# A change to a kernel

A Trainium2 kernel in raw Bass. Each change is traced through the code before it is run; then its result is given, and at the end why.

## The inputs

From the reference program:

~~~python
kernel_name = 'mk_seq_preln_d2_jaxref_r8_4c7b14'
~~~

The reference program's inputs, by name, type and shape:

~~~text
L0_attn_z: float32 [4, 1024, 128]
L0_attn_W_qkv: float32 [384, 128]
L0_ffn_w_gate: float32 [352, 128]
L0_ffn_w_up: float32 [352, 128]
L0_ffn_w_down: float32 [128, 352]
L1_attn_w_qkv: float32 [384, 128]
L1_attn_w_out: float32 [128, 128]
L1_attn_b_out: float32 [128]
L1_ffn_router_w: float32 [128, 8]
L1_ffn_w1: float32 [8, 128, 512]
L1_ffn_w2: float32 [8, 512, 128]
L1_ffn_bias: float32 [1, 1, 128]
~~~

## The kernel

This version passes the check below. Parts that the changes do not touch are left out, as marked.

~~~python
from contextlib import ExitStack
import numpy as np
import concourse.bass as bass
from concourse import mybir
F32 = mybir.dt.float32
BF16 = mybir.dt.bfloat16
I32 = mybir.dt.int32
U32 = mybir.dt.uint32
ALU = mybir.AluOpType
ACT = mybir.ActivationFunctionType
AX = mybir.AxisListType
B, N, D = 4, 1024, 128
H, DH = 16, 8
P = 128
TOK = B * N
T = TOK // P
TB = N // P
CH = 512
NCH = TOK // CH
TC = CH // P
HG = 4
G = B * H // HG
VH = DH + 1
VW = 32
# ... lines 25 to 31 left out
E = 8
F = 512
FE = F // P
CAP = TOK // E
SLOTS = 2 * E * CAP
ROW = D + 3
WHO = D + 2
EPS = 1e-5
EXP_BITS = 0x7F800000
HALF_MAGIC = 1.5 * 2.0 ** 22
# ... lines 42 to 48 stand in the diff
        self.engine, self.sem, self.n = engine, sem, 0
    def inc(self, instruction):
        self.n += 1
# ... lines 52 to 57 left out
class Program:
    def __init__(self, nc, ctx):
# ... lines 60 to 65 left out
        self.qs = nc.dram_tensor("q_parts", [PARTS, B * D, N], BF16, kind="Internal").ap()
        self.ks = nc.dram_tensor("k_parts", [PARTS, B * D, N], BF16, kind="Internal").ap()
        self.qr = nc.dram_tensor("q_rot_parts", [PARTS, B * D, N], BF16, kind="Internal").ap()
        self.kr = nc.dram_tensor("k_rot_parts", [PARTS, B * D, N], BF16, kind="Internal").ap()
        self.taken = nc.dram_tensor("tokens_taken", [SLOTS, ROW], F32, kind="Internal").ap()
        self.made = [nc.dram_tensor(f"tokens_made{k}", [TOK, D], F32, kind="Internal").ap() for k in range(2)]
class FfnWeights:
    def __init__(self, p, c):
        nc = p.nc
        def sb(name, shape):
            return c.enter_context(nc.sbuf_tensor(name, shape, F32))
# ... lines 77 to 89 left out
    def load(self, sp, w_gate, w_up, w_down):
        sp.dma_start(self.rawd[:, :], w_down).then_inc(self.s_w, 16)
        for k, w in enumerate((w_gate, w_up)):
            sp.dma_start(self.raw[:, 3 * k:3 * k + 2, :], w[0:2 * P, :].rearrange("(t q) d -> q t d", q=P)).then_inc(self.s_w, 16)
        sp.wait_ge(self.s_z, 2)
        for k, w in enumerate((w_gate, w_up)):
            sp.dma_start(self.raw[0:FC[2][1], 3 * k + 2, :], w[2 * P:I, :]).then_inc(self.s_w, 16)
# ... lines 97 to 131 left out
def load_phase(p, x, fw, w_gate, w_up, w_down):
    nc = p.nc
    with ExitStack() as c:
        s_x = [c.enter_context(nc.semaphore(f"batch_loaded{b}")) for b in range(B)]
# ... lines 136 to 138 left out
        def _(sp):
            xv = x.rearrange("b (t p) d -> p (b t) d", p=P)
            for b in range(B):
                sp.dma_start(p.X[:, b * TB:(b + 1) * TB, :], xv[:, b * TB:(b + 1) * TB, :]).then_inc(s_x[b], 16)
            fw.load(sp, w_gate, w_up, w_down)
        @block.vector
        def _(dve):
            for b in range(B):
# ... lines 147 to 149 left out
        def _(pool):
# ... lines 151 to 155 left out
            for m in (p.ident, p.identb):
                ch.inc(pool.affine_select(out=m[:, :], in_=m[:, :], compare_op=ALU.not_equal, fill=1.0,
                                          base=0, pattern=[[-1, P]], channel_multiplier=1))
            ch.inc(pool.affine_select(out=p.maskb[:, :], in_=p.maskb[:, :], compare_op=ALU.is_gt, fill=0.0,
# ... lines 160 to 179 left out
def project_phase(p, w_qkv, stacks, fw):
# ... lines 181 to 185 left out
    with ExitStack() as c:
        def sb(name, shape, dt=F32):
            return c.enter_context(nc.sbuf_tensor(tag + name, shape, dt))
        def sem(name):
            return c.enter_context(nc.semaphore(name))
# ... lines 191 to 207 left out
        U = len(units)
# ... lines 209 to 216 left out
        def _(pe):
# ... lines 218 to 221 left out
            def bank(u):
                if u >= 2:
                    pe.wait_ge(s_tk, u - 1)
                return psT[u % 2]
# ... lines 226 to 302 left out
        def _(pool):
# ... lines 304 to 309 left out
            pool.wait_ge(stacks.s_clear, stacks.CLEARS)
# ... lines 311 to 313 left out
        def _(sp):
# ... lines 315 to 319 left out
            for u, (ci, k) in enumerate(units):
# ... lines 321 to 324 left out
                if u >= AFTER:
                    if u == AFTER:
                        for i in range(STORES):
                            sp.wait_ge(s_st[i], 16 * len(range(i, u + 1, STORES)))
                        sp.wait_ge(stacks.s_clear, stacks.CLEARS)
                    for to, src, s_ld in first_group[:SHARE]:
                        sp.dma_start(to, src).then_inc(s_ld, 16)
                    del first_group[:SHARE]
            for i in range(STORES):
                sp.wait_ge(s_st[i], 16 * len(range(i, U, STORES)))
class Values:
# ... lines 336 to 341 left out
    def fill(self, pool, st, g):
        pool.tensor_copy(self.v[st][:, :, :, 0:DH], self.values[:, bass.ds(g, 1), :, :].rearrange(
            "p o t (h d) -> p (o t) h d", d=DH)).then_inc(self.s_v, 1)
class Plain(Values):
# ... lines 346 to 364 left out
    def top_copies(self, g):
        todo = []
# ... lines 367 to 379 left out
    def rest_copies(self, g):
        todo = []
# ... lines 382 to 392 left out
        for to, src in self.top_copies(g):
            sp.dma_start(to, src).then_inc(self.s_lt[g % self.SETS], 16)
    def load_rests(self, sp, g):
        for to, src in self.rest_copies(g):
            sp.dma_start(to, src).then_inc(self.s_lr[g % 2], 16)
class Rotary(Values):
    def __init__(self, p, c):
# ... lines 400 to 402 left out
        self.stacks = [[c.enter_context(nc.sbuf_tensor(f"rotary_stack{n}_{i}", [P, HG, N], BF16)) for i in range(2)]
                       for n in range(len(self.sources))]
        self.s_ld = [c.enter_context(nc.semaphore(f"stacks_loaded{i}")) for i in range(2)]
        self.CLEARS = 2 * (len(self.sources) + 1)
        self.LOAD = 16 * PARTS * len(self.sources)
# ... lines 408 to 412 left out
    def copies(self, st, g):
        todo = []
# ... lines 415 to 423 left out
    def load(self, sp, st, g):
        for dst, src in self.copies(st, g):
            sp.dma_start(dst, src).then_inc(self.s_ld[st], 16)
def softmax_phase(p, stacks, rotary, fw):
# ... lines 428 to 451 left out
    with ExitStack() as c:
        def sb(name, shape, dt=F32):
            return c.enter_context(nc.sbuf_tensor(name, shape, dt))
        def sem(name):
            return c.enter_context(nc.semaphore(name))
# ... lines 457 to 464 left out
        psM = [c.enter_context(nc.psum_tensor(f"psM{i}", [P, 2, CH], F32)) for i in range(2)]
        psO = c.enter_context(nc.psum_tensor("psO", [P, CH], F32))
        s_sh = sem("shift_loaded")
        s_s, s_e = sem("scores_made"), sem("exps_done")
# ... lines 469 to 478 left out
        def _(pe):
# ... lines 480 to 502 left out
            def two_scores(g, half, i):
                cq, j = half // TB, half % TB
                u0 = (g * HALVES + half) * HG + i
                for part, (q, k) in enumerate(((tq[g % 3], tk[g % 3]), (xq[g % 2], xk[g % 2]))):
                    for n in range(2):
# ... lines 508 to 514 left out
                        if part == 1:
                            ins.then_inc(s_s, 1)
            def av(g, half, part):
                n = g * HALVES + half
                cq, j = half // TB, half % TB
                if part == 0:
                    if half == 0:
                        pe.wait_ge(stacks.s_v, g + 1)
# ... lines 523 to 532 left out
            def tops_of(g):
                pe.wait_ge(stacks.s_lt[g % 3], stacks.TOP_LOAD * (g // 3 + 1))
            def exp_group(g):
                pe.wait_ge(stacks.s_lr[g % 2], stacks.REST_LOAD * (g // 2 + 1))
# ... lines 537 to 576 left out
        def _(act):
            def keep(g, cq):
                act.wait_ge(s_av, g * HALVES + (cq + 1) * TB)
                if cq == 0 and g >= 2:
                    act.wait_ge(s_m, use["merge", g - 2, 0] + 1)
                act.activation(O[g % 2][:, cq * CH:(cq + 1) * CH], psO[:, :], ACT.Copy).then_inc(s_ev, 1)
            for g in range(G):
                for half in range(HALVES):
# ... lines 585 to 587 left out
                    for i, h in enumerate(HEADS):
                        u = n * HG + i
                        act.wait_ge(s_s, u + 1)
# ... lines 591 to 598 left out
        def _(dve):
# ... lines 600 to 627 left out
            def merge(g):
                n = use["merge", g, 0]
                b, hg = g // HG, g % HG
                ps = psM[n % 2][:, :, :].rearrange("p e (x w) -> p (e x) w", w=VW)
# ... lines 632 to 634 left out
                dve.reciprocal(rd[:, :], ps[:, :, DH]).then_inc(s_mg, 1)
                dve.wait_ge(s_mg, 2 * g + 1)
                dve.tensor_tensor(y[:, :, :], ps[:, :, 0:DH], bc(rd[:, :], DH), ALU.mult).then_inc(s_r, 1)
# ... lines 638 to 651 left out
        def _(pool):
            rotary.clear(pool)
            for g in range(2, G):
                pool.wait_ge(s_av, (g - 1) * HALVES)
                stacks.fill(pool, g % 2, g)
        @block.sync
        def _(sp):
            stacks.load_tops(sp, 1)
            stacks.load_rests(sp, 1)
            stacks.load_tops(sp, 2)
            for g in range(G):
# ... lines 663 to 666 left out
                if g:
                    sp.wait_ge(s_s, g * UNITS)
                    if g + 1 < G:
                        stacks.load_rests(sp, g + 1)
                    if g + 2 < G:
                        stacks.load_tops(sp, g + 2)
# ... lines 673 to 694 left out
        kind, n, h = num
# ... lines 696 to 716 left out
def paced(tasks, banks, kept, patient=()):
    left, done, order = list(tasks), {}, []
    names = {t[0] for t in left}
    vector, bank, now = 0.0, [0.0] * banks, 0.0
    while left:
        best = None
        for t in left:
            label, kind, cost, needs, first = t
            if any(x in names and x not in done for x in needs):
                continue
            ready = max([first] + [done[x] for x in needs if x in done])
            if kind == "slot":
                at = max(ready, min(bank))
# ... lines 730 to 734 left out
            key = begin - (URGENT if label[0] == "m" and ready <= vector else 0.0) + (PATIENT if label in patient else 0.0)
            if best is None or key < best[0]:
                best = (key, begin, at, t)
        _, begin, at, t = best
        label, kind, cost, needs, first = t
        while kept and kept[0] <= begin:
            kept.pop(0)
# ... lines 742 to 744 left out
        if kind in ("slot", "vector"):
            vector = end
        if kind == "slot":
            bank[bank.index(min(bank))] = end + 0.5
        done[label] = end
        now = max(now, at)
# ... lines 751 to 758 stand in the diff
        tasks.append((("x", n, c), "slot", 0.7, [("round_x", n, c)], 0.0))
    for t in range(TB):
        tasks.append((("g", n, t), "slot", 0.5, [("x", n, t // TC)], 0.0))
    tasks.append((("silu", n), "other", 6.0, [("g", n, t) for t in range(TB)], 0.0))
    for t in range(TB):
        tasks.append((("u", n, t), "slot", 0.5, [("silu", n)], 0.0))
        if t % 2:
            tasks.append((("round_h", n, t // 2), "vector", 7.0, [("u", n, t), ("u", n, t - 1)], 0.0))
    for c in range(2):
        for t in range(c * TC, (c + 1) * TC):
            tasks.append((("h", n, t), "slot", 0.55, [("round_h", n, t // 2), ("d", n, c - 1)], 0.0))
        tasks.append((("d", n, c), "slot", 0.7, [("h", n, t) for t in range(c * TC, (c + 1) * TC)], 0.0))
        tasks.append((("stats", n, c), "vector", 1.2, [("d", n, c)], 0.0))
    tasks.append((("norm", n, "p"), "vector", 3.8, [("stats", n, 0), ("stats", n, 1)], 0.0))
    for c in range(2):
        tasks.append((("apply", n, "p", c), "vector", 1.4, [("norm", n, "p")], 0.0))
        tasks.append((("px", n, c), "slot", 0.7, [("apply", n, "p", c)], 0.0))
    earlier = []
    for c in range(2):
        for k in range(2):
            tasks.append((("a", n, c, k), "slot", 2.5, [("px", n, c)] + earlier, 0.0))
            tasks.append((("s", n, c, k), "slot", 3.0, [("a", n, c, k)], 0.0))
# ... lines 781 to 787 stand in the diff
    return [(("m", g, half), "slot", 0.9, [("m", g, half - 1), ("fy", g // HG - 1, half)], first) for half in range(2)]
def choice_tasks(b, first):
    tasks = []
    for c in range(2):
        tasks.append((("fy", b, c), "slot", 0.7, [("m", b * HG + HG - 1, c), ("fo", b, c - 1)], first))
        tasks.append((("fo", b, c), "slot", 0.7, [("fy", b, c)], first))
        tasks.append((("stats_out", b, c), "vector", 1.8, [("fo", b, c)], first))
    tasks.append((("norm", b, "r"), "vector", 3.8, [("stats_out", b, 0), ("stats_out", b, 1)], first))
    for c in range(2):
        tasks.append((("apply", b, "r", c), "vector", 1.4, [("norm", b, "r")], first))
    for c in range(2):
        tasks.append((("rt", b, c), "slot", 0.7, [("apply", b, "r", c), ("l", b, c - 1), ("fo", b, 1)], first))
        tasks.append((("l", b, c), "slot", 0.2, [("rt", b, c)], first))
    tasks.append((("top", b), "vector", 0.5, [("l", b, 0), ("l", b, 1)], first))
    tasks.append((("choice_exp", b), "other", 2.5, [("top", b)], first))
    tasks.append((("choose", b), "vector", 8.0, [("choice_exp", b)], first))
    tasks.append((("ps", b), "slot", 3.0, [("choose", b)], first))
    tasks.append((("send", b), "other", 0.5, [("ps", b)], first))
    return tasks
def late_phase(p, fw, stacks, s_sent, rotary, w_qkv, w_out, b_out, router):
    nc = p.nc
    seq = causal_order()
    sums = causal_sums(seq)
    U = len(seq)
    place = {s: i for i, s in enumerate(seq)}
    done = {x: i + 1 for i, (_, x) in enumerate(sorted(sums.items()))}
    SUMS = len(done)
    made = [place["den", d // TB, d % TB] for d in range(NDEN)]
# ... lines 816 to 834 stand in the diff
    for i, plan in enumerate(plans):
        n0 = len(bank_of)
        for _, label in plan:
# ... lines 838 to 844 stand in the diff
    by_act, kept_at, counts = set(), {}, {"dve": 0, "act": 0}
    for label, k in use.items():
        act_keeps = label[1] == 0 and label[0] in ("x", "g", "h", "px")
# ... lines 848 to 852 left out
    slot_label = list(use)
    lead_kept = {e: max(kept_at[x][1] for x in slot_label[:LEAD_SLOTS] if kept_at[x][0] == e) for e in ("act", "dve")}
    rows_at, units, hq_at = {}, [], {}
    for plan in plans:
        for _, label in plan:
            if label[0] == "round_x":
                rows_at["x", label[1], label[2]] = len(rows_at) + 1
            if label[0] == "apply" and label[2] != "f":
                rows_at["px" if label[2] == "p" else "rt", label[1], label[3]] = len(rows_at) + 1
# ... lines 862 to 866 left out
    with ExitStack() as c:
        def sb(name, shape, dt=F32):
            return c.enter_context(nc.sbuf_tensor(name, shape, dt))
        def sem(name):
            return c.enter_context(nc.semaphore(name))
        values = sb("late_values", [P, 2 * HG, TB, HG * DH])
        pr = [sb(f"cprobs{i}", [P, HG, 2, CH]) for i in range(2)]
        ex = [sb(f"exps{i}", [P, 2, CH], BF16) for i in range(EX)]
        O = [sb(f"rotary_sums{i}", [P, N]) for i in range(2)]
        den = sb("den", [P, G * NDEN])
# ... lines 877 to 886 left out
        rot, rot2 = area[:, 0:CH], area[:, CH:2 * CH]
        rest = area[:, 2 * CH:4 * CH].rearrange("p (b n) -> p b n", b=2)
        PART = PARTS * CH // 2
        part = [x.bitcast(BF16).rearrange("p (j n) -> p j n", j=PARTS) for x in (
            area[:, 4 * CH:4 * CH + PART], ht_area[:, 0:PART], ht_area[:, PART:2 * PART])]
        w = sb("l_w", [P, 5, D])
        y, yt = sb("l_y", [P, TB, D]), sb("l_yt", [P, CH])
        wo, bias, rw = sb("l_wo", [P, D]), sb("l_bias", [P, D]), sb("l_router", [P, E])
        means, stds = [sb(f"l_mv{i}", [P, TB, 2]) for i in range(2)], [sb(f"l_rstd{i}", [P, TB]) for i in range(2)]
        ve, tmp = sb("l_ve", [P, TB]), sb("l_tmp", [P, TB])
        rd = sb("l_rden", [P, NDEN])
        tri, ones = sb("r_tri", [P, P]), sb("r_ones", [P, P])
        ids_i, ids = sb("r_ids_i", [P, E], I32), sb("r_ids", [P, E])
        top, total = sb("r_top", [P, TB]), sb("r_total", [P, TB])
        lg, e = sb("r_logits", [P, TB, E]), sb("r_ex", [P, TB, E])
        best, which = sb("r_best", [P, TB, 8]), sb("r_which", [P, TB, 8], U32)
        whichf = sb("r_whichf", [P, 2, TB])
        hot, before = sb("r_hot", [P, 2, TB, E]), sb("r_before", [P, 2, TB, E])
        taken, pos, full = sb("r_taken", [P, 2, E]), sb("r_pos", [P, 2, TB]), sb("r_full", [P, 2, TB])
# ... lines 906 to 910 left out
        s_f, s_kd, s_ka = sem("banks_filled"), sem("banks_kept_by_dve"), sem("banks_kept_by_act")
# ... lines 912 to 917 left out
        s_s, s_e = sem("cscores_made"), sem("cexps_done")
# ... lines 919 to 922 left out
        def bank(label):
            return banks[bank_of[use[label]]]
        def wait_kept(engine, label):
            by, count = kept_at[label]
            engine.wait_ge(s_ka if by == "act" else s_kd, count)
        def wait_read(engine, label):
            engine.wait_ge(s_f, use[label] + 1)
# ... lines 930 to 932 left out
        def _(pe):
            def part_of(g, cq, j, h, out):
                a = first_column(cq, j)
                kr, qr = stacks.stacks[3][g % 2], stacks.stacks[2][g % 2]
# ... lines 937 to 943 left out
            def scores(g, u):
                n = g * U + u
                kind, x, y_ = seq[u]
                if n >= 3:
                    pe.wait_ge(s_e, n - 2)
                to = psS[n % 3]
                if kind == "den":
                    q, k = stacks.stacks[0][g % 2], stacks.stacks[1][g % 2]
                    for kh in range(2):
                        ins = pe.matmul(to[:, kh, :], q[:, x, y_ * P:(y_ + 1) * P], k[:, x, kh * CH:(kh + 1) * CH],
                                        start=True, stop=True)
                elif kind == "wide":
                    cq, halves = WIDE[x]
                    for half, pieces in enumerate(halves):
                        for j, col in pieces:
                            a = first_column(cq, j)
                            ins = part_of(g, cq, j, y_, to[:, half, col:col + CH - a])
                else:
                    for h in range(HG):
                        col = h % 2 * LONE
                        ins = part_of(g, x, TC * x + 2, h, to[:, h // 2, col:col + LONE])
                ins.then_inc(s_s, 1)
            def chunk_sum(g, kind, x, chunk):
                if kind == "wide":
                    cq, halves = WIDE[x]
                    parts = halves[chunk]
                    last = place[kind, x, HG - 1]
                else:
                    cq, parts, last = x, [(TC * x + 2, 0)], place[kind, x, 0]
                pe.wait_ge(s_e, g * U + last + 1)
                if (kind, x, chunk) == ("wide", 0, 0):
                    pe.wait_ge(stacks.s_v, g + 1)
                if chunk == 0 and kind == "wide" and x < 2 and (g or x):
                    pe.wait_ge(s_ev, g * 2 + x)
                for j, col in parts:
                    a = first_column(cq, j)
                    for h in range(HG):
                        rhs = pr[QUAD_ORDER.index((kind, x)) % 2][:, h, chunk, col:col + CH - a]
                        ins = pe.matmul(psO[VW * h:VW * h + VH, a:CH], v[g % 2][:, j, h, :], rhs,
                                        start=(j == 0), stop=(kind == "lone"), skip_group_check=True)
                ins.then_inc(s_av, 1)
            def fill(label):
# ... lines 986 to 988 left out
                to = bank(label)
                if earlier[use[label]] is not None:
                    wait_kept(pe, slot_label[earlier[use[label]]])
                if kind in ("x", "px", "rt"):
                    pe.wait_ge(s_rows, rows_at[label])
                    for i in range(TC):
                        t = label[2] * TC + i
                        rows = send[:, n % 2, t, 0:D] if kind == "rt" else xn[:, t, :]
# ... lines 997 to 1027 left out
                elif kind == "fy":
# ... lines 1029 to 1031 left out
                elif kind == "fo":
                    wait_kept(pe, ("fy", n, label[2]))
                    for i in range(TC):
                        ins = pe.matmul(to[:, i * P:(i + 1) * P], yt[:, i * P:(i + 1) * P], wo[:, :], start=True, stop=True)
                elif kind == "l":
                    wait_kept(pe, ("rt", n, label[2]))
                    for i in range(TC):
                        ins = pe.matmul(to[:, i * E:(i + 1) * E], yt[:, i * P:(i + 1) * P], rw[:, :], start=True, stop=True)
                else:
                    pe.wait_ge(s_hot, n + 1)
                    pe.wait_ge(s_c, 5)
                    flat = 2 * TB * E
                    pe.matmul(to[:, 0:flat], tri[:, :], hot[:, :, :, :].rearrange("p k t e -> p (k t e)"), start=True, stop=False)
                    ins = pe.matmul(to[:, 0:flat], ones[:, :], before[:, :, :, :].rearrange("p k t e -> p (k t e)"),
# ... lines 1046 to 1059 left out
            ins.then_inc(s_wt, 1)
            pe.wait_ge(s_wk, KEPT)
            for _, label in plans[0]:
# ... lines 1063 to 1088 stand in the diff
            def keep_weights():
                act.wait_ge(s_wt, 1)
                act.activation(wd[:, 0:2, :], banks[1][:, 0:2 * P].rearrange("p (c d) -> p c d", c=2), ACT.Copy).then_inc(s_wk, 1)
# ... lines 1092 to 1107 left out
            def work(label):
                kind, n = label[:2]
                if kind == "silu" and n:
                    wait_kept(act, ("g", n, TB - 1))
                    act.activation(gate[:, :, :], gate[:, :, :], ACT.Silu).then_inc(s_si, 1)
                elif kind == "choice_exp":
                    act.wait_ge(s_sub, n + 1)
                    act.activation(e[:, :, :], e[:, :, :], ACT.Exp).then_inc(s_ex, 1)
                elif label in by_act:
                    act.wait_ge(s_f, use[label] + 1)
                    if kind in ("x", "px"):
                        cc = label[2]
                        if kind == "px":
                            wait_read(act, ("u", n, cc * TC + TC - 1))
                        act.activation(xt[:, cc * CH:(cc + 1) * CH], bank(label), ACT.Copy).then_inc(s_ka, 1)
                    elif kind == "g":
                        act.activation(gate[:, label[2], :], bank(label)[:, 0:I], ACT.Silu).then_inc(s_ka, 1)
                    else:
                        t = label[2]
                        if t >= TC:
                            wait_read(act, ("d", n, t // TC - 1))
                        act.activation(ht[:, t % HTS, :, :], bank(label)[:, 0:3 * P].rearrange("p (c d) -> p c d", c=3),
                                       ACT.Copy).then_inc(s_ka, 1)
            def exps(g, u):
                kind, x, y_ = seq[u]
                n = g * U + u
                if kind == "den":
                    d = x * TB + y_
                    if g * NDEN + d >= EX:
                        act.wait_ge(s_e, made[(d - EX) % NDEN] + (g if d >= EX else g - 1) * U + 1)
                    act.wait_ge(s_s, n + 1)
                    at = g * NDEN + y_ * HG + x
                    act.activation(ex[y_ % EX][:, :, :], psS[n % 3][:, :, :], ACT.Exp, scale=SCALE,
                                   accum_out=den[:, at:at + 1]).then_inc(s_e, 1)
                    return
                quad = QUAD_ORDER.index((kind, x))
                older, other = QUAD_ORDER[quad - 2], g if quad >= 2 else g - 1
                if y_ == 0 and other >= 0:
                    act.wait_ge(s_av, other * SUMS + done[older[0], older[1], 1 if older[0] == "wide" else 0])
                act.wait_ge(s_s, n + 1)
                if kind == "wide":
                    act.activation(pr[quad % 2][:, y_, :, :], psS[n % 3][:, :, :], ACT.Exp, scale=SCALE).then_inc(s_e, 1)
                else:
                    act.activation(pr[quad % 2][:, :, 0, 0:LONE],
                                   psS[n % 3][:, :, :].rearrange("p b (h n) -> p (b h) n", n=LONE), ACT.Exp,
                                   scale=SCALE).then_inc(s_e, 1)
# ... lines 1154 to 1169 stand in the diff
            ch = Chain(dve, s_d)
            applied, rounded = [], []
            def norm(n, kind):
# ... lines 1173 to 1187 left out
            def apply(n, kind, cc):
# ... lines 1189 to 1220 left out
            def round_hidden(n, i):
                after_last_round()
                dve.wait_ge(s_kd, max(kept_at["u", n, 2 * i][1], kept_at["u", n, 2 * i + 1][1]))
# ... lines 1224 to 1227 left out
            def add_rows(n, cc, label):
                xs = p.X[:, n * TB + cc * TC:n * TB + (cc + 1) * TC, :].rearrange("p t d -> p (t d)")
                dve.tensor_tensor(xs, xs, bank(label), ALU.add).then_inc(s_kd, 1)
# ... lines 1231 to 1233 left out
            def two_parts(u, src, release):
# ... lines 1235 to 1243 left out
                else:
                    ins.then_inc(s_kd, 1)
                    dve.wait_ge(s_kd, release)
                dve.tensor_copy(at[:, 1, :], rest[:, u % 2, :]).then_inc(s_p1, 1)
            def plain_unit(label):
# ... lines 1249 to 1251 left out
                ch.link(dve.tensor_tensor(rot[:, :], bank(label), tab[:, 0, at:at + CH], ALU.mult))
                two_parts(unit_at[label], bank(label), kept_at[label][1])
            def turned_unit(label):
                n, cc, k = label[1:]
                at = cc * CH
                dve.tensor_tensor(rot2[:, :], bank(label), tab[:, 1, at:at + CH], ALU.mult).then_inc(s_kd, 1)
                dve.wait_ge(s_kd, kept_at[label][1])
                ch.link(dve.tensor_tensor(rot[:, :], rot[:, :], rot2[:, :], ALU.add))
                two_parts(unit_at[label], rot[:, :], None)
            def merge(label):
                g, half = label[1:]
                b, hg = g // HG, g % HG
                if half == 0:
                    dve.wait_ge(s_e, (g + 1) * U)
                    if g:
                        dve.wait_ge(s_kd, kept_at["m", g - 1, 1][1])
# ... lines 1268 to 1270 left out
                if b and hg == 0:
                    wait_read(dve, ("fy", b - 1, half))
# ... lines 1273 to 1275 left out
                src = bank(label).rearrange("p (t h w) -> p t h w", t=TC, w=VW)[:, :, :, 0:DH]
                to = y[:, half * TC:(half + 1) * TC, hg * HG * DH:(hg + 1) * HG * DH].rearrange("p t (h d) -> p t h d", d=DH)
                dve.tensor_tensor(to, src, r, ALU.mult).then_inc(s_kd, 1)
                if hg == HG - 1:
                    dve.wait_ge(s_kd, kept_at[label][1])
                    dve.engine_nop().then_inc(s_y, 1)
            def stats_out(b, cc):
                dve.wait_ge(s_kd, kept_at["fo", b, cc][1])
# ... lines 1284 to 1287 left out
            def shift_logits(b):
                dve.wait_ge(s_kd, kept_at["l", b, 1][1])
                ch.link(dve.tensor_reduce(top[:, :], lg[:, :, :], AX.X, ALU.max))
                dve.tensor_tensor(e[:, :, :], lg[:, :, :], bc(top[:, :], E), ALU.subtract).then_inc(s_sub, 1)
            def choose(b):
# ... lines 1293 to 1295 left out
                ch.link(dve.tensor_tensor(e[:, :, :], e[:, :, :], bc(total[:, :], E), ALU.mult))
# ... lines 1297 to 1305 left out
                for k in range(2):
                    ch.inc(dve.tensor_tensor(hot[:, k, :, :], ids[:, :].unsqueeze(1).broadcast_to([P, TB, E]),
                                             bc(whichf[:, k, :], E), ALU.is_equal))
# ... lines 1309 to 1316 left out
            def make_slots(label):
# ... lines 1318 to 1320 left out
                dve.tensor_tensor(flat, bank(label)[:, 0:2 * TB * E], flat, ALU.mult).then_inc(s_kd, 1)
                dve.wait_ge(s_kd, kept_at[label][1])
# ... lines 1323 to 1325 left out
                ch.link(dve.tensor_scalar(whichf[:, 1, :], whichf[:, 1, :], float(CAP), float(E * CAP), ALU.mult, ALU.add))
# ... lines 1327 to 1329 left out
            def work(label):
                kind, n = label[:2]
                if kind == "norm":
                    norm(n, label[2])
                elif kind == "apply":
                    apply(n, label[2], label[3])
# ... lines 1336 to 1339 left out
                elif kind == "stats":
                    dve.wait_ge(s_kd, kept_at["d", n, label[2]][1])
                    stats_of(n, label[2])
                elif kind == "stats_out":
                    stats_out(n, label[2])
# ... lines 1345 to 1350 left out
                elif kind == "ps":
                    make_slots(label)
                elif kind in SLOT_KINDS and label not in by_act:
                    dve.wait_ge(s_f, use[label] + 1)
                    cc = label[2]
                    if kind in ("x", "px"):
# ... lines 1357 to 1361 left out
                        dve.tensor_copy(xt[:, cc * CH:(cc + 1) * CH], bank(label)).then_inc(s_kd, 1)
                    elif kind == "g":
# ... lines 1364 to 1366 left out
                        dve.tensor_copy(gate[:, cc, :], bank(label)[:, 0:I]).then_inc(s_kd, 1)
                    elif kind == "u":
# ... lines 1369 to 1372 left out
                        dve.tensor_tensor(gate[:, cc, :], gate[:, cc, :], bank(label)[:, 0:I], ALU.mult).then_inc(s_kd, 1)
                    elif kind == "h":
                        if cc >= TC:
                            wait_read(dve, ("d", n, 0))
                        dve.tensor_copy(ht[:, cc % HTS, :, :], bank(label)[:, 0:3 * P].rearrange("p (c d) -> p c d", c=3)
                                        ).then_inc(s_kd, 1)
                    elif kind in ("d", "fo"):
# ... lines 1380 to 1384 left out
                    elif kind == "v":
                        if n >= 2:
                            dve.wait_ge(stacks.s_v, HG * (n - 1))
                        at = (n % 2) * HG
                        dve.tensor_copy(values[:, at:at + HG, cc * TC:(cc + 1) * TC, :].rearrange("p g t w -> p t g w"),
                                        bank(label).rearrange("p (t g w) -> p t g w", t=TC, g=HG)).then_inc(s_kd, 1)
                        if cc == 1:
                            dve.wait_ge(s_kd, kept_at[label][1])
                            dve.engine_nop().then_inc(s_vk, 1)
                    elif kind in ("fy", "rt"):
                        if kind == "fy" and (n or cc):
                            wait_read(dve, ("fo", n, 0) if cc else ("l", n - 1, 1))
                        if kind == "rt":
                            wait_read(dve, ("l", n, 0) if cc else ("fo", n, 1))
                        dve.tensor_copy(yt[:, :], bank(label)).then_inc(s_kd, 1)
                    else:
                        dve.tensor_copy(lg[:, cc * TC:(cc + 1) * TC, :].rearrange("p t e -> p (t e)"),
                                        bank(label)[:, 0:TC * E]).then_inc(s_kd, 1)
            def keep(g, cq):
                dve.wait_ge(s_av, g * SUMS + done["lone", cq, 0])
                if cq == 0 and g >= 2:
                    wait_read(dve, ("m", g - 2, 1))
                dve.tensor_copy(O[g % 2][:, cq * CH:(cq + 1) * CH], psO[:, :]).then_inc(s_ev, 1)
            dve.memset(psO[:, :], 0.0).then_inc(s_oz, 1)
            for to in banks:
# ... lines 1410 to 1430 stand in the diff
            zeros = send[:, :, :, :].rearrange("p b t d -> p (b t d)")
            pool.memset(zeros, 0.0).then_inc(s_zm, 1)
# ... lines 1433 to 1435 left out
            cc.link(pool.iota(ids_i[:, :], pattern=[[1, E]], base=0, channel_multiplier=0))
            cc.inc(pool.tensor_copy(ids[:, :], ids_i[:, :]))
            cc.inc(pool.affine_select(out=tri[:, :], in_=tri[:, :], compare_op=ALU.is_gt, fill=0.0,
# ... lines 1439 to 1450 left out
            def fill_values(g):
                n = g // HG
                pool.wait_ge(s_vk, n + 1)
                if g >= 2:
                    pool.wait_ge(s_av, (g - 1) * SUMS)
                pool.tensor_copy(v[g % 2][:, :, :, 0:DH], values[:, g % (2 * HG), :, :].rearrange(
                    "p t (h d) -> p t h d", d=DH)).then_inc(stacks.s_v, 1)
            def work(label):
                kind, n = label[:2]
                if kind in ("a", "s"):
                    u = unit_at[label]
                    pool.wait_ge(s_p1, u + 1)
                    pool.tensor_tensor(part[u % STORES][:, 2, :], rest[:, u % 2, :], part[u % STORES][:, 1, :],
                                       ALU.subtract).then_inc(s_p2, 1)
                elif kind == "load":
                    fill_values(n * HG)
                    if n == 0:
                        fill_values(1)
                elif kind == "send":
                    if n >= 2:
                        for k in range(2):
                            pool.wait_ge(s_sent[k][n % 2], 16 * TB * (n // 2))
                    pool.iota(send[:, n % 2, :, WHO].bitcast(I32), pattern=[[P, TB]], base=n * N,
                              channel_multiplier=1).then_inc(s_who, 1)
                    pool.wait_ge(s_who, n + 1)
                    pool.wait_ge(s_slot, n + 1)
                    for k in range(2):
                        for i in range(TB):
                            pool.indirect_dma_start(
                                p.taken[:, :], bass.IndirectOffsetOnAxis(ap=slots[:, k, n * TB + i:n * TB + i + 1], axis=0),
                                send[:, n % 2, i, :], None, bounds_check=SLOTS - 1, oob_is_err=False).then_inc(s_sent[k][n % 2], 16)
# ... lines 1482 to 1499 stand in the diff
            sp.dma_start(raw[:, 0:3, :], w_qkv.rearrange("(t p) d -> p t d", p=P)).then_inc(s_w, 16)
            sp.dma_start(raw[:, 3, :], w_out).then_inc(s_w, 16)
            sp.dma_start(bias[:, :], b_out.unsqueeze(0).broadcast_to([P, D])).then_inc(s_w, 16)
            sp.dma_start(rw[:, :], router).then_inc(s_w, 16)
# ... lines 1504 to 1506 left out
            def work(label):
                kind, n = label[:2]
                if kind in ("a", "s"):
                    cc, k = label[2:]
                    u = unit_at[label]
                    to = dst[k if kind == "a" else 2 + k]
                    sp.wait_ge(s_p2, u + 1)
                    sp.dma_start(to[:, n * D:(n + 1) * D, cc * CH:(cc + 1) * CH].rearrange("j p n -> p j n"),
                                 part[u % STORES]).then_inc(s_st[u % STORES], 16)
                elif kind == "load":
                    U1 = 8 * (n + 1)
                    for i in range(STORES):
                        sp.wait_ge(s_st[i], 16 * len(range(i, U1, STORES)))
                    if n == 0:
                        sp.wait_ge(stacks.s_clear, stacks.CLEARS)
                    else:
                        sp.wait_ge(s_s, (n * HG - 1) * U)
                    stacks.load(sp, n * HG % 2, n * HG)
                    if n == 0:
# ... lines 1526 to 1543 stand in the diff
    LOADS = E
    KEPT = 4
    SHARES = (1, 1, 2, 4)
    share = [i for i, n in enumerate(SHARES) for _ in range(n)]
    with ExitStack() as c:
        def sb(name, shape, dt=F32):
            return c.enter_context(nc.sbuf_tensor(name, shape, dt))
        def sem(name):
            return c.enter_context(nc.semaphore(name))
        a, w = sb("e_w1", [P, E, F]), sb("e_w2", [P, E, FE, D])
# ... lines 1554 to 1568 left out
        s_bk = [sem(f"back_loaded{b}") for b in range(B)]
# ... lines 1570 to 1573 left out
        def _(pool):
            for s in range(NS):
                pool.wait_ge(s_yk, s + 1)
                who = xe[s % LOADS][:, :, WHO:ROW].bitcast(U32)
                for t in range(TC):
                    pool.indirect_dma_start(p.made[s // E][:, :], bass.IndirectOffsetOnAxis(ap=who[:, t, :], axis=0),
# ... lines 1580 to 1582 left out
        def _(sp):
            sp.dma_start(bt[:, :], bias.rearrange("a b d -> (a b) d").broadcast_to([P, D])).then_inc(s_b, 16)
            for e in range(E):
# ... lines 1586 to 1590 left out
            def all_scattered(k):
                for i in range(KEPT):
                    sp.wait_ge(s_sc[i], ROWS * (E // KEPT) * (k + 1))
# ... lines 1594 to 1604 left out
            for k in range(2):
                all_scattered(k)
                mv = p.made[k].rearrange("(t p) d -> p t d", p=P)
                for b in range(B):
# ... lines 1609 to 1611 left out
            for b in range(B):
                sp.wait_ge(s_x, 1 + B + b + 1)
                sp.dma_start(ov[:, b * TB:(b + 1) * TB, :], p.X[:, b * TB:(b + 1) * TB, :]).then_inc(s_o, 16)
            sp.wait_ge(s_o, 16 * B)
        @block.tensor
        def _(pe):
# ... lines 1618 to 1624 left out
            def hidden(s):
                if s < E:
                    pe.wait_ge(s_we[share[s]], 32 * SHARES[share[s]])
                pe.wait_ge(s_xk, s + 1)
                for f2 in range(2):
                    if s:
                        pe.wait_ge(s_g, s * 2 + f2 - 1)
                    for f in range(2):
                        at = (2 * f2 + f) * P
                        ins = pe.matmul(psH[f2][:, f, :], a[:, s % E, at:at + P], xet[s % 2][:, :], start=True, stop=True)
                    ins.then_inc(s_h, 1)
            def down(s):
# ... lines 1637 to 1639 left out
                for t in range(TC):
                    for f in range(FE):
                        ins = pe.matmul(psY[s % 2][:, t * P:(t + 1) * P], ht[s % 2][:, f, t * P:(t + 1) * P],
                                        w[:, s % E, f, :], start=(f == 0), stop=(f == FE - 1))
# ... lines 1644 to 1663 left out
        def _(dve):
# ... lines 1665 to 1676 left out
            def add(k, b):
                dve.wait_ge(s_bk[b], 16 * (k + 1))
                dve.wait_ge(s_x, 1 + k * B)
# ... lines 1680 to 1694 left out
def build(nc, ins, outs):
    (z, w_qkv0, w_gate, w_up, w_down, w_qkv1, w_out, b_out, router, w1, w2, bias, cos, sin) = ins
    with ExitStack() as ctx:
        p = Program(nc, ctx)
        s_sent = [[ctx.enter_context(nc.semaphore(f"choice{k}_sent{i}")) for i in range(2)] for k in range(2)]
        with ExitStack() as c0:
            stacks = Rotary(p, c0)
# ... lines 1702 to 1727 left out
    ins = [nc.dram_tensor(n, a.shape, mybir.dt.from_np(a.dtype), kind="ExternalInput").ap() for n, a in arrays.items()]
# ... lines 1729 to 1732 left out
~~~

## The check

Each version is built for the chip and then run in the instruction-level simulator with its race detector on. The run must end, and the outputs must be finite and agree with the reference within bounds. A version can fail by a data race, a semaphore race, a deadlock, NaN or inf, wrong values, a read of memory that it has not written, or a refusal by the build. The simulator fills memory that was never written with NaN and refuses most reads of bytes that still belong to an earlier tile.

## Change 1, to the kernel above

~~~diff
--- before.py
+++ after.py
@@ -42,7 +42,6 @@
 NUDGE = 1.0 - 2.0 ** -24
 MASKED = -1.0e30
 RSQRT_BITS = 1597463007.0
-LOAD_AT = 151.0
 FILL_AT = 12
 class Chain:
     def __init__(self, engine, sem):
@@ -751,8 +750,8 @@
         order.append((now, label))
         left.remove(t)
     return order
-def middle_tasks(n):
-    tasks = [(("norm", n, "f"), "vector", 3.8, [], 0.0)]
+def middle_tasks(n, U):
+    tasks = [(("norm", n, "f"), "vector", 3.8, [("s", n - 1, 1, 1), ("v", n - 1, 1)], 0.0)]
     for c in range(2):
         tasks.append((("apply", n, "f", c), "vector", 1.4, [("norm", n, "f")], 0.0))
         tasks.append((("round_x", n, c), "vector", 5.0, [("apply", n, "f", c)], 0.0))
@@ -781,7 +780,7 @@
             earlier = [("s", n, c, k)]
         tasks.append((("v", n, c), "slot", 0.7, [("px", n, c)], 0.0))
     last = [("s", n, c, k) for c in range(2) for k in range(2)] + [("v", n, c) for c in range(2)]
-    first = LOAD_AT if n else 0.0
+    first = (n * HG - 1) * U + 1.0 if n else 0.0
     tasks.append((("load", n), "other", 0.5, last, first))
     return tasks
 def merge_tasks(g, first):
@@ -816,19 +815,19 @@
     EX, STORES, HTS = 2, 3, TC
     LOAD, v, s_ld = stacks.LOAD, stacks.v, stacks.s_ld
     after = {max(u for u, x in sums.items() if x == ("lone", cq, 0)) + 1: cq for cq in range(2)}
-    kept = sorted(i * U + u for i in range(-1, HG) for u in after if i * U + u >= 0)
+    kept = sorted(g * U + u for g in range(G) for u in after)
     merge_at = max(after) - U + 2.0
-    plans = [paced(middle_tasks(0), 7, [])]
+    tasks, patient = [], set()
     for b in range(B):
-        tasks, patient = [], set()
         if b:
-            tasks += merge_tasks(b * HG - 1, merge_at) + choice_tasks(b - 1, merge_at)
-            patient = {t[0] for t in tasks if t[0][0] not in ("m", "fy", "fo")}
-        if b + 1 < B:
-            tasks += middle_tasks(b + 1)
-        for i in range(HG - 1):
-            tasks += merge_tasks(b * HG + i, (i + 1) * U + merge_at)
-        plans.append(paced(tasks, 1, list(kept), patient))
+            tasks += middle_tasks(b, U)
+        for g in range(b * HG, min((b + 1) * HG, G - 1)):
+            tasks += merge_tasks(g, (g + 1) * U + merge_at)
+        if b < B - 1:
+            choice = choice_tasks(b, (b + 1) * HG * U + merge_at)
+            tasks += choice
+            patient |= {t[0] for t in choice if t[0][0] not in ("fy", "fo")}
+    plans = [paced(middle_tasks(0, U), 7, []), paced(tasks, 1, kept, patient)]
     plans.append(paced(merge_tasks(G - 1, 0.0) + choice_tasks(B - 1, 0.0), 7, []))
     SLOT_KINDS = ("x", "g", "u", "h", "d", "px", "a", "s", "v", "m", "fy", "fo", "rt", "l", "ps")
     use, bank_of, earlier = {}, [], []
@@ -838,7 +837,7 @@
             if label[0] in SLOT_KINDS:
                 k = len(bank_of)
                 use[label] = k
-                ring = 7 if i in (0, B + 1) else 1
+                ring = 1 if i == 1 else 7
                 bank_of.append((k - n0) % ring)
                 earlier.append(max((x for x in range(k) if bank_of[x] == bank_of[k]), default=None))
     LEAD_SLOTS = sum(1 for _, x in plans[0] if x[0] in SLOT_KINDS)
@@ -1063,26 +1062,24 @@
                 fill(label)
             pe.wait_ge(s_ka, lead_kept["act"])
             pe.wait_ge(s_kd, lead_kept["dve"])
-            for b in range(B):
-                todo = list(plans[b + 1])
-                for i in range(HG):
-                    g = b * HG + i
-                    pe.wait_ge(s_ld[g % 2], LOAD * (g // 2 + 1))
-                    for u in range(U):
-                        scores(g, u)
-                        if g and u + U in sums:
-                            chunk_sum(g - 1, *sums[u + U])
-                        if u in sums:
-                            chunk_sum(g, *sums[u])
-                        while todo and todo[0][0] <= i * U + u:
-                            fill(todo.pop(0)[1])
-                for _, label in todo:
-                    fill(label)
+            todo = list(plans[1])
+            for g in range(G):
+                pe.wait_ge(s_ld[g % 2], LOAD * (g // 2 + 1))
+                for u in range(U):
+                    scores(g, u)
+                    if g and u + U in sums:
+                        chunk_sum(g - 1, *sums[u + U])
+                    if u in sums:
+                        chunk_sum(g, *sums[u])
+                    while todo and todo[0][0] <= g * U + u:
+                        fill(todo.pop(0)[1])
+            for _, label in todo:
+                fill(label)
             for u in sorted(sums):
                 if u >= U:
                     chunk_sum(G - 1, *sums[u])
             pe.wait_ge(s_e, G * U)
-            for _, label in plans[B + 1]:
+            for _, label in plans[2]:
                 fill(label)
         @block.scalar
         def _(act):
@@ -1154,16 +1151,15 @@
             keep_weights()
             for _, label in plans[0]:
                 work(label)
-            for b in range(B):
-                todo = list(plans[b + 1])
-                for i in range(HG):
-                    for u in range(U):
-                        exps(b * HG + i, u)
-                        while todo and todo[0][0] <= i * U + u:
-                            work(todo.pop(0)[1])
-                for _, label in todo:
-                    work(label)
-            for _, label in plans[B + 1]:
+            todo = list(plans[1])
+            for g in range(G):
+                for u in range(U):
+                    exps(g, u)
+                    while todo and todo[0][0] <= g * U + u:
+                        work(todo.pop(0)[1])
+            for _, label in todo:
+                work(label)
+            for _, label in plans[2]:
                 work(label)
         @block.vector
         def _(dve):
@@ -1410,21 +1406,19 @@
                 dve.memset(to[FC[2][1]:P, 2 * P:3 * P], 0.0).then_inc(s_oz, 1)
             for _, label in plans[0]:
                 work(label)
-            for b in range(B):
-                todo = list(plans[b + 1])
-                for i in range(HG):
-                    g = b * HG + i
-                    for u in range(U):
-                        if g and u + U in after:
-                            keep(g - 1, after[u + U])
-                        if u in after:
-                            keep(g, after[u])
-                        while todo and todo[0][0] <= i * U + u:
-                            work(todo.pop(0)[1])
-                for _, label in todo:
-                    work(label)
+            todo = list(plans[1])
+            for g in range(G):
+                for u in range(U):
+                    if g and u + U in after:
+                        keep(g - 1, after[u + U])
+                    if u in after:
+                        keep(g, after[u])
+                    while todo and todo[0][0] <= g * U + u:
+                        work(todo.pop(0)[1])
+            for _, label in todo:
+                work(label)
             keep(G - 1, 1)
-            for _, label in plans[B + 1]:
+            for _, label in plans[2]:
                 work(label)
         @block.gpsimd
         def _(pool):
@@ -1482,18 +1476,16 @@
             for _, label in plans[0]:
                 work(label)
             pool.wait_ge(s_zs, 128)
-            for b in range(B):
-                todo = list(plans[b + 1])
-                for i in range(HG):
-                    g = b * HG + i
-                    for u in range(U):
-                        if u == FILL_AT and (g + 1) % HG and g:
-                            fill_values(g + 1)
-                        while todo and todo[0][0] <= i * U + u:
-                            work(todo.pop(0)[1])
-                for _, label in todo:
-                    work(label)
-            for _, label in plans[B + 1]:
+            todo = list(plans[1])
+            for g in range(G):
+                for u in range(U):
+                    if u == FILL_AT and (g + 1) % HG and g:
+                        fill_values(g + 1)
+                    while todo and todo[0][0] <= g * U + u:
+                        work(todo.pop(0)[1])
+            for _, label in todo:
+                work(label)
+            for _, label in plans[2]:
                 work(label)
         @block.sync
         def _(sp):
@@ -1526,18 +1518,16 @@
                         stacks.load(sp, 1, 1)
             for _, label in plans[0]:
                 work(label)
-            for b in range(B):
-                todo = list(plans[b + 1])
-                for i in range(HG):
-                    g = b * HG + i
-                    for u in range(U):
-                        if u == 1 and (g + 1) % HG and g:
-                            sp.wait_ge(s_s, g * U)
-                            stacks.load(sp, (g + 1) % 2, g + 1)
-                        while todo and todo[0][0] <= i * U + u:
-                            work(todo.pop(0)[1])
-                for _, label in todo:
-                    work(label)
+            todo = list(plans[1])
+            for g in range(G):
+                for u in range(U):
+                    if u == 1 and (g + 1) % HG and g:
+                        sp.wait_ge(s_s, g * U)
+                        stacks.load(sp, (g + 1) % 2, g + 1)
+                    while todo and todo[0][0] <= g * U + u:
+                        work(todo.pop(0)[1])
+            for _, label in todo:
+                work(label)
 def expert_phase(p, s_sent, w1, w2, bias, out):
     nc = p.nc
     NS = 2 * E
~~~

### Trace

1. Hunks in order.
- `LOAD_AT` goes.
- `middle_tasks(n, U)`: its first norm now needs `("s", n-1, 1, 1)` and `("v", n-1, 1)`, and `load` starts at `(n*HG-1)*U+1`.
- Plans: one long plan replaces four. `kept`, merges and choices now use global times.
- Ring: plan 1 gets one bank, plans 0 and 2 get seven.
- PE, Activation, Vector, Pool and SP: one loop over `g in range(G)`, one `todo`, compared with `g*U+u`. The tail uses `plans[2]`, and SP has none. The places touched include banks, `s_f`/`s_kd`/`s_ka`, `s_st`, `s_p1`/`s_p2`, `s_v`/`s_vk`, `s_ld`, values, `area`, `ht_area`.

2. Names. Is `LOAD_AT` read elsewhere? The only printed use is replaced. `plans` has 3 entries, and `plans[1]` and `plans[2]` exist. The loop `for i, plan in enumerate(plans)` gives rings 7, 1, 7. G = 4*16/4 = 16, so g runs 0..15. `kept` is consumed by `kept.pop(0)` once, in the only call that gets it, and no printed line reads it later.

3. What is U? `seq` has den pieces (4 by 8 = 32), wide pieces by HG, and lone pieces. With four wide quads and two lones, U = 50, and then (1*4-1)*50+1 = 151, the old constant. The sequence itself is left out, but the match is exact.

4. Are all tasks present once? For b=0: merges 0..3, choice 0 at 200+merge_at. For b=1: middle 1 was never added at b=0, and is added now; merges 4..7, choice 1. For b=2: middle 2, merges 8..11, choice 2 at 600+merge_at. For b=3: middle 3, `min(16, 15)` gives merges 12..14, no choice. Plan 2 has merge 15 and choice 3. Middle 0 is in plan 0. This is the old set, with the old times shifted to global ones.

5. Can middle 1 start in plan 1? It needs `("s",0,1,1)`, which is not in `names` there, so the need is skipped; plan 0 did it. Middle 2 needs middle 1's last units, which are in `names`. Units are therefore numbered in batches of eight, and `U1 = 8*(n+1)` still means all units through batch n.

6. Does each load come before the group that waits for it? PE waits `s_ld[g%2]` at group 4n, time 200n. Counting printed costs, a middle takes about 94 vector units, 6 for silu, and half-unit bank gaps, so some 115 to 125 with keeps and merges. Middle 1 ends near 122 and its load lands at 151, before 200. Middle 2, sharing with choice 0 (about 26), ends near 265 and its load lands at 351, before 400. Middle 3 ends near 390, load at 551, before 600. The slack is large.

7. Values ring. `v` for n=3 overwrites the slots of batch 1 and waits `s_v >= HG*(n-1)` = 8. That count comes from `fill_values(7)` on Pool at g=6, u=12, time 312. Would Vector wait too early and hold up `keep`? v(3,·) comes after at least 3*94 vector units plus merges, choice 0 and gaps, near 385, past 312. For n=2 the count 4 comes at time 112, and v(2) is near 260. No cycle from this wait.

8. Fill order on Pool: g=1 comes with load 0, then 2 and 3 at u=12 of groups 1 and 2, then 4 from load(1), then 5 at g=4. `s_v` stays in order of g, also for 8 and 12.

9. `load` on SP waits `s_st[i] >= 16*len(range(i, 8*(n+1), 3))`. Can a unit of the next batch satisfy it? Unit 24 uses `part[0]` and `s_st[0]`, as unit 21 does. Reusing `part[0]` must follow unit 21's store; that wait is in left-out lines of `two_parts` or its neighbours. With one store per semaphore in flight, the count stays meaningful even if middle 3's first units precede load(2).

10. New overlap: Pool at load(2), time 351, runs `fill_values(8)`, waiting `s_av >= 7*SUMS`, whose last sum PE issues a little after time 350. Middle 3's units may now fall just there (start near 350 to 360). Pool stuck there cannot subtract later units. Vector can still do two more, because `rest[:, u % 2, :]` has two halves. A third would start about 6 to 7 after 351. A cycle needs the last sum of group 6 to lie beyond that. `merge_at = max(after) - U + 2.0`, and `after` is in unprinted sums, yet `FILL_AT = 12` bounds its likely place. If the lag is about five, PE issues the sum before that third unit. This is not closed, only unlikely.

11. Aliases. `part[1]` and `part[2]` lie in `ht_area[:, 0:2*PART]`, 1536 words, exactly `ht` of 4*3*128. Formerly PE passed the `s_ld` wait of group 4n before it filled middle n+1's slots, and that load followed all stores. Now the plan boundary that put middle 2's `h` slots after PE's wait at group 4 is gone. What orders ht's write after stores 13 and 14? The `h` branch shows only `s_f` and, for cc >= 4, `("d", n, 0)`. The `g` branch before it has three lines left out, and `norm` and `apply` are left out too. A wait on `s_st` there would cover both; since h depends on g through silu, u and round_h, it would be in time. The printed lines do not decide it.

12. The same question for `area`: `rot` and `rest` share it with something, likely `gate` (not printed). Pool's last read of `rest` precedes the store of that unit, so an `s_st` wait would cover it as well.

13. Merge and `O`: `keep(g,0)` at g>=2 does `wait_read(dve, ("m", g-2, 1))`. m(g-2) is planned at (g-1)*50+merge_at, before keep(g,0) in group g. m(4,half) needs fy(0,half), now inside one plan, so the wait in `merge` refers to an earlier slot.

14. Choice work: `yt` is used by fy, fo, rt and l only, with waits on earlier labels. Choices of successive batches are 200 apart. `send[n%2]` waits `s_sent`. None of it depended on plan boundaries.

15. Bank handover: plan 1 slots all use bank 0, each waiting for the previous keep via `earlier`. Plan 2 is preceded by `pe.wait_ge(s_e, G*U)` as before.

16. Weighing. Counts, task set, rings and load deadlines hold. First in rank of risk is the lost ordering of `ht`/`gate` after the part stores (a data race if no unseen wait exists). Next is the Pool wait at 351. The added need on s and v of the previous batch fits buffers that carry their own waits. The riskiest new access is middle 2's copy into `ht`; one printed line that closes part of it is `needs` on `("s", n - 1, 1, 1)`. The forecast is a pass, with a data race as the main alternative.

Verdict before the run: it passes the check (chance of passing: 66 in 100).

### Result

The version deadlocked.

~~~text
DeadlockException: Deadlock detected!
simulate(): machine quiescent with 10 timeline(s) still parked — deadlock:
  Core 0: DVE waits for PE, PE waits for DVE.
  Core 0: DVE is stuck at I-20942 (TensorCopy, kernel.py:1395): banks_filled (Sem153) is 146 and must be >= 200. PE I-14866 (Matmult, kernel.py:1034) would add 1, but comes 4 instructions after I-14862, where PE is stuck; 81 more instructions would add to it.
  Core 0: PE is stuck at I-14862 (EventSemaphore, just before kernel.py:1034): banks_kept_by_dve (Sem154) is 125 and must be >= 126. DVE I-20942 (TensorCopy, kernel.py:1395) would add 1, but DVE is stuck at it; 82 more instructions would add to it.
  Core 0: ACT is stuck at I-18477 (Activation, kernel.py:1137): cscores_made (Sem177) is 414 and must be >= 415. PE I-14869 (Matmult, kernel.py:952) would add 1, but comes 6 instructions after I-14862, where PE is stuck; 385 more instructions would add to it.
  Core 0: SP is stuck at I-22478 (DMACopy, kernel.py:425): cscores_made (Sem177) is 414 and must be >= 450. PE I-14869 (Matmult, kernel.py:952) would add 1, but comes 6 instructions after I-14862, where PE is stuck; 385 more 
~~~

## Trying a fix

DVE stands at the `yt` copy and needs banks_filled 200 at 146. The only printed wait there that fits is `fy`'s on `("l", n - 1, 1)`. PE stands in the following `fo`, whose `wait_kept` of `fy` needs 126 at 125. At score 414 this is batch 1 in group 8: `l` of batch 0 is slot 199, `fy` slot 145. Replacing the per-batch plans lets middle 3 go before batch 0's patient choice, which the old flush finished first. This repair frees `fy` from `l` and restores the order of the choices. Requiring `l` before `fy` in the plan would likely delay merges or the load. `O[1]` is idle after the batch's last merge, so `fy` can use it, with the next `keep` into it waiting for `fo`. Requiring `ps` before the next `stats_out` keeps the other choice buffers in batch order.

~~~diff
--- before.py
+++ after.py
@@ -791,5 +791,5 @@
         tasks.append((("fy", b, c), "slot", 0.7, [("m", b * HG + HG - 1, c), ("fo", b, c - 1)], first))
         tasks.append((("fo", b, c), "slot", 0.7, [("fy", b, c)], first))
-        tasks.append((("stats_out", b, c), "vector", 1.8, [("fo", b, c)], first))
+        tasks.append((("stats_out", b, c), "vector", 1.8, [("fo", b, c), ("ps", b - 1)], first))
     tasks.append((("norm", b, "r"), "vector", 3.8, [("stats_out", b, 0), ("stats_out", b, 1)], first))
     for c in range(2):
@@ -1032,5 +1032,6 @@
                     wait_kept(pe, ("fy", n, label[2]))
                     for i in range(TC):
-                        ins = pe.matmul(to[:, i * P:(i + 1) * P], yt[:, i * P:(i + 1) * P], wo[:, :], start=True, stop=True)
+                        at = label[2] * CH + i * P
+                        ins = pe.matmul(to[:, i * P:(i + 1) * P], O[1][:, at:at + P], wo[:, :], start=True, stop=True)
                 elif kind == "l":
                     wait_kept(pe, ("rt", n, label[2]))
@@ -1389,9 +1390,8 @@
                             dve.engine_nop().then_inc(s_vk, 1)
                     elif kind in ("fy", "rt"):
-                        if kind == "fy" and (n or cc):
-                            wait_read(dve, ("fo", n, 0) if cc else ("l", n - 1, 1))
-                        if kind == "rt":
-                            wait_read(dve, ("l", n, 0) if cc else ("fo", n, 1))
-                        dve.tensor_copy(yt[:, :], bank(label)).then_inc(s_kd, 1)
+                        if kind == "rt" and (n or cc):
+                            wait_read(dve, ("l", n, 0) if cc else ("l", n - 1, 1))
+                        to = O[1][:, cc * CH:(cc + 1) * CH] if kind == "fy" else yt[:, :]
+                        dve.tensor_copy(to, bank(label)).then_inc(s_kd, 1)
                     else:
                         dve.tensor_copy(lg[:, cc * TC:(cc + 1) * TC, :].rearrange("p t e -> p (t e)"),
@@ -1401,4 +1401,6 @@
                 if cq == 0 and g >= 2:
                     wait_read(dve, ("m", g - 2, 1))
+                    if g > HG and g % HG == 1:
+                        wait_read(dve, ("fo", g // HG - 1, 1))
                 dve.tensor_copy(O[g % 2][:, cq * CH:(cq + 1) * CH], psO[:, :]).then_inc(s_ev, 1)
             dve.memset(psO[:, :], 0.0).then_inc(s_oz, 1)
~~~

`fy` no longer waits for a later slot, and `rt` waits only for `l` slots that the plan now puts before it. No SBUF is added. The new wait in `keep` needs `fo` planned before groups 5, 9 and 13 store their first half, likely some fifty steps later. The main risks are middle 3's load coming after group 12's wait, an unseen read of `O`, and left-out waits on `area` or `ht`. A pass is somewhat more likely than not. Chance of passing: 60 in 100.

The patched version passed the check.

The run confirms the patched schedule as a whole; it was not run on a chip. This is a cure: `fy` no longer waits for a later slot. That `O[1]` is free half by half was guessed, since the reads of `O` are left out. The price is order: `keep` waits for `fo` in groups 5, 9 and 13, and `stats_out` follows the previous batch's `ps`. No hunk was tested alone.

## Why change 1 failed

A wait must not need an instruction planned later on the queue that it holds up. The rule comes from the code and the message. Before the change, the flush at the end of each batch's plan put every `l` of batch n-1 ahead of `fy` of batch n; the single plan had no need in its place. Both engines would block on these semaphores on a chip too (not run).

The trace in hindsight. Step 14 went wrong in "with waits on earlier labels", "Choices of successive batches are 200 apart" and "None of it depended on plan boundaries". It took start times for finish times and never matched `("l", n - 1, 1)` against the needs of `fy`. Of the choice labels, `patient` leaves out only `fy` and `fo`, so `rt` and `l` may be delayed.

Step 6 charged choice 0 as if it ran promptly and had middle 3 end near 390. The message refutes this: index 145 leaves 105 slots of plan 1 before `fy(1,0)`, while three middles (40 slots each) would alone take 120. Steps 7 and 10 used the same timetable and fall with it: the first `a` of middle 3 needs at least 109 slots of plan 1 before it, so neither its units near 350 to 360 nor its `v` near 385 can be right, as `fy(1,0)` itself comes after time 400.

Step 4's "with the old times shifted to global ones" does not hold for the middles: middle n + 1 used to start with batch n's plan, and now only its needs hold it back. Step 16 ranked the `ht` race first and missed the cycle. Steps 10 to 12 raised possible faults. The patched version keeps the lines they name and drew no report; the failing run got past score 351 without sticking in step 10's cycle. That settles nothing about a chip.

To carry over. When several static plans are merged into one, check for each wait that an old plan boundary had satisfied that the new order, by a need or otherwise, still puts the awaited label before the work that the wait holds up; low-priority tasks can finish after the next batch's start.
